# A change to a kernel

A Trainium2 kernel in raw Bass. Each change is traced through the code before it is run; then its result is given, and at the end why.

## The inputs

From the reference program:

~~~python
kernel_name = 'mk_vit_tower_postln_d1_tok_img1024_r4_bcb6dd'
~~~

The reference program's inputs, by name, type and shape:

~~~text
x: float32 [16, 3, 96, 96]
L0_tok_W: float32 [256, 768]
L0_tok_b: float32 [256]
L0_tok_cls_token: float32 [1, 1, 256]
L0_tok_pos_embedding: float32 [1, 37, 256]
L0_attn_ln1_g: float32 [256]
L0_attn_ln1_b: float32 [256]
L0_attn_ln2_g: float32 [256]
L0_attn_ln2_b: float32 [256]
L0_attn_q_U: float32 [256, 16, 48]
L0_attn_q_V: float32 [16, 48, 16]
L0_attn_q_b: float32 [16, 16]
L0_attn_k_U: float32 [256, 16, 48]
L0_attn_k_V: float32 [16, 48, 16]
L0_attn_k_b: float32 [16, 16]
L0_attn_v_U: float32 [256, 16, 48]
L0_attn_v_V: float32 [16, 48, 16]
L0_attn_v_b: float32 [16, 16]
L0_attn_out_U: float32 [256, 192]
L0_attn_out_V: float32 [192, 256]
L0_attn_out_b: float32 [256]
L0_attn_fc1_U: float32 [256, 128]
L0_attn_fc1_V: float32 [128, 1024]
L0_attn_fc1_b: float32 [1024]
L0_attn_fc2_U: float32 [1024, 128]
L0_attn_fc2_V: float32 [128, 256]
L0_attn_fc2_b: float32 [256]
L0_ffn_gate_w: float32 [15, 256]
L0_ffn_fc1_w: float32 [15, 512, 256]
L0_ffn_fc1_b: float32 [15, 512]
L0_ffn_geglu_mult: float32 [15, 256]
L0_ffn_fc2_w: float32 [15, 256, 256]
L0_ffn_fc2_b: float32 [15, 256]
L0_ffn_s_fc1_w: float32 [1024, 256]
L0_ffn_s_fc1_b: float32 [1024]
L0_ffn_s_geglu_mult: float32 [512]
L0_ffn_s_fc2_w: float32 [256, 512]
L0_ffn_s_fc2_b: float32 [256]
~~~

## The kernel

This version passes the check below. Parts that the changes do not touch are left out, as marked.

~~~python
from contextlib import ExitStack
import numpy as np
import concourse.bass as bass
from concourse import mybir
F32 = mybir.dt.float32
BF16 = mybir.dt.bfloat16
I32 = mybir.dt.int32
U32 = mybir.dt.uint32
ACT = mybir.ActivationFunctionType
ALU = mybir.AluOpType
AX = mybir.AxisListType
P = 128
B, CH, IMG, PATCH = 16, 3, 96, 16
NPATCH = (IMG // PATCH) ** 2
S = NPATCH + 1
T = B * S
NH = 2
HB = B // NH
HT = T // NH
HP = HB * NPATCH
D = 256
DC = D // P
KP = CH * PATCH * PATCH // P
EC = 256 + B * NPATCH
# ... lines 25 to 34 left out
E, TOPK, F, FS = 15, 3, 256, 512
NS = FS // F
NE = NS + E
FC = F // P
W1C, W2C = DC * 2 * F, FC * D
WC = W1C + W2C
SHARED_COLS = WC + 3 * FC
# ... lines 42 to 47 left out
PSLOT = (1, 2, 4, 5, 0, 3)
TT = 5
LAST = T - (TT - 1) * P
SQ = 32
NQ = P // SQ
QT = HT // NQ
TPAD = TT * P
EPS = 1e-5
OP_BANK = (0, 2)
HM_BANK, Z2_BANK, MO_BANK = 6, 4, 2
SUM_BANK = (6, 7, 5, 4, 3)
WARMS = 9
LOG_COLS = 32
NEWTON = 3
BIG = 3e38
TM = 64
PT = P // TM
NT = ((T * TOPK - E) // TM + E + PT - 1) // PT
NTT = NT * PT
SUMS = 32
PC = P // SUMS
KS = TOPK * SUMS
NSUM = (T + SUMS - 1) // SUMS
SUM_LAST = T - (NSUM - 1) * SUMS
YC = PC * (TT - 1)
# ... lines 73 to 78 stand in the diff
NXG = 6
NYS = 4
NAR = 4
ROWS_AHEAD = 4
LESS_TO = (3, 6, 9, E - 1)
SLOTS_END = 11
MULT_POOL, MULT_MLP = 5, 7
EARLY = 8
_v = 0
def _col(n):
    global _v
    _v += n
    return _v - n
C_TOKB, C_POS, C_CLS = _col(DC), _col(DC * S), _col(DC)
C_LN1G, C_LN1B, C_LN2G, C_LN2B = _col(DC), _col(DC), _col(DC), _col(DC)
C_QB, C_KB, C_VB = _col(DC), _col(DC), _col(DC)
C_FC1B, C_RES = _col(FIC), _col(2 * DC)
NVEC = _v
_v = 0
C_ID, C_BLK, C_GRP, C_CAUS, C_ROWS, C_HEAD = _col(P), _col(HR), _col(DC * G3), _col(S), _col(RB * 4), _col(H)
NCST = _v
_v = 0
C_TRI, C_IOTA, C_TILE, C_128E, C_CA = _col(P), _col(P), _col(NTT), _col(E), _col(E)
C_VALID, C_RESET, C_INV = _col(TT * E), _col(TT * E), _col(TOPK * TT)
C_PLACE, C_FIRST = _col(1), _col(TOPK * TT)
C_DST, C_DUMP = _col(TOPK * TT), _col(NT)
C_TILE_TM = _col(NT)
C_COL = _col(TOPK * TT)
NRTE = _v
def vit_tower_kernel(nc, embed, vecs, csts, vrows, ut, out_u, out_v, fc1_u, fc1_v, fc2_u, fc2_v,
                     gate, shared, experts, mults, bias1, rtes, b2, out, comb_dram, x_dram, y_dram):
    ctx = ExitStack()
    with ctx:
        def sb(name, shape, dt=F32):
            return ctx.enter_context(nc.sbuf_tensor(name, shape, dt))
        def sem(name):
            return ctx.enter_context(nc.semaphore(name))
        emb_mem = sb("embed_sb", [P, KP * EC])
        emb = emb_mem[:, :].rearrange("p (k n) -> p k n", k=KP)
        tw_sb, pt_sb = emb[:, :, 0:D], emb[:, :, D:EC]
        pt_mem, tw_mem = emb_mem[:, 0:KP * B * NPATCH], emb_mem[:, KP * B * NPATCH:KP * EC]
# ... lines 120 to 129 left out
        h0_mem = sb("h0", [P, DC * T])
        xn_mem = sb("xn", [P, DC * T])
        xn = xn_mem[:, :].rearrange("p (c t) -> p c t", c=DC)
        cT_mem = sb("cT", [P, DC * T])
        cT = cT_mem[:, :].rearrange("p (c t) -> p c t", c=DC)
        h1_mem = sb("h1", [P, DC * T])
        h1 = h1_mem[:, :].rearrange("p (c t) -> p c t", c=DC)
        hs = sb("hs", [P, DC, T])
        hs_mem = hs[:, :, :].rearrange("p c t -> p (c t)")
        wres = sb("wres", [P, E * WC])
        room = [EARLY * WC]
        def within(cols):
            at = room[0]
            room[0] += cols
            assert room[0] <= E * WC
            return wres[:, at:at + cols]
        attn_at = room[0]
        qT, kT, vT = (within(DC * T).rearrange("p (c t) -> p c t", c=DC) for _ in range(3))
# ... lines 148 to 150 left out
        ut_sb = wres[:, attn_at:attn_at + 3 * DC * RB * D].rearrange("p (i c b d) -> p i c b d", i=3, c=DC, b=RB)
        soft_mem = within(4 * H * S)
        wqkv = within(3 * DC * D).rearrange("p (i c d) -> p i c d", i=3, c=DC)
        h3 = sb("h3", [P, DC, T])
# ... lines 155 to 160 left out
        ln_mem = sb("ln_mem", [P, 2 * DC * T])
        xc, sq = (ln_mem[:, i * DC * T:(i + 1) * DC * T].rearrange("p (n c t) -> p n c t", n=NH, c=DC)
# ... lines 163 to 169 left out
        nw_i = sb("nw_i", [P, QT], I32)
        sd = sb("ln_sd", [P, NH, QT])
        rs = sb("ln_rs", [P, NH, QT])
        fill = sb("fill", [P, HT], BF16)
        qst = sb("qst", [P, 2, DC, 2 * S])
        dsc, prob = (soft_mem[:, i * 2 * H * S:(i + 1) * 2 * H * S].rearrange("p (a h s) -> p a h s", a=2, h=H)
                     for i in range(2))
        wT = soft_mem[:, 0:3 * DC * D].rearrange("p (i c d) -> p i c d", i=3, c=DC)
        mx = sb("mx", [P, 2, H])
        rsm = sb("rsm", [P, 2, H])
        pair_mem = sb("pair_mem", [P, NG * QROWS + 2 * H * DV])
        pT = [m.rearrange("p (g q) -> p g q", g=NG)
              for m in (pair_mem[0:G3 * S, 0:NG * QROWS], within(NG * QROWS)[0:G3 * S, :])]
        v3 = pair_mem[0:G3 * S, NG * QROWS:].rearrange("p (u h d) -> p u h d", u=2, h=H)
        cx_mem = sb("cx", [P, D])
        cx = cx_mem[:, :].rearrange("p (h d) -> p h d", h=H)
        f1u = sb("f1u", [P, DC, R_MLP])
        f1v = sb("f1v", [P, FI])
        f2u = sb("f2u", [P, FIC, R_MLP])
        f2v = sb("f2v", [P, D])
        gw = sb("gw", [P, DC, E])
        lg = sb("lg", [P, TT, LOG_COLS])
        top = sb("top", [P, TT, 8])
        rep = sb("rep", [P, TT, LOG_COLS])
        g1 = sb("g1", [P, TT])
# ... lines 195 to 201 stand in the diff
        mult = sb("mult", [P, E * FC])
        rte = sb("rte", [P, NRTE])
        tri_bf = sb("tri_bf", [P, P], BF16)
        ones_bf = sb("ones_bf", [P, P], BF16)
        zrow = sb("zrow", [P, D])
        mask = sb("mask", [P, TT + 1, E], BF16)
        rank = sb("rank", [P, TT * E])
        over = sb("over", [P, 5, E])
        over_i = sb("over_i", [P, E], I32)
        slot = sb("slot", [P, TT * E])
        jump = sb("jump", [P, TT * E])
        pick = pair_mem[:, 0:2 * TOPK * TT * E].rearrange("p (v q n) -> p v q n", v=2, q=TOPK)
        picked = sb("picked", [P, 2, TOPK * TT])
        pick_i = sb("pick_i", [P, TOPK * TT], I32)
        within_i = sb("within_i", [P, TOPK * TT], I32)
        low_bits = sb("low_bits", [P, TOPK * TT], I32)
        tm_t = sb("tm_t", [P, TOPK * TT])
        start_t = sb("start_t", [P, TOPK * TT])
        place = sb("place", [P, 2, TOPK * TT])
        upper = sb("upper", [P, TOPK * TT])
        owner_f = sb("owner_f", [P, NOVER])
        owner_i = sb("owner_i", [P, NOVER], I32)
        tab = sb("tab", [P, 3, NT])
        gather_i = sb("gather_i", [P, NT], U32)
        dest_i = sb("dest_i", [P, NT], U32)
        stats = sb("stats", [P, TT, 6])
        moments = sb("moments", [P, TT, 2])
        dev = sb("dev", [P, 3, TT])
        hm = pt_mem[:, 0:FIC * HT].rearrange("p (f t) -> p f t", f=FIC)
        z1 = tw_mem[:, 0:T].rearrange("p (n t) -> p n t", n=NH)
        z2 = tw_mem[:, T:2 * T].rearrange("p (n t) -> p n t", n=NH)
        xg = pt_mem[:, 0:NXG * D].rearrange("p (i d) -> p i d", i=NXG)
        hot = pt_mem[:, NXG * D:NXG * D + TOPK * TT * P // 2].bitcast(BF16).rearrange("p (q s) -> p q s", q=TOPK * TT)
        hot_mem = tw_mem[:, 0:(TOPK * TT * 5 * NT + 1) // 2].bitcast(BF16)
        hot_val = hot_mem[:, 0:TOPK * TT * 4 * NT].rearrange("p (q v i) -> p q v i", q=TOPK * TT, v=4)
# ... lines 237 to 243 stand in the diff
        owner = pt_mem[:, owner_at:owner_at + NOVER * E].rearrange("p (i e) -> p i e", e=E)
        a_sh = xn_mem[:, 0:3 * HT].rearrange("p (u t) -> p u t", u=3)
        a_late = h1_mem[:, 2 * F:2 * F + T]
        gel = h0_mem[:, 0:2 * HT].rearrange("p (j t) -> p j t", j=2)
        xT = cT_mem[:, 0:2 * D].rearrange("p (a c s) -> p a c s", a=2, c=DC)
        aT = cT_mem[:, 2 * D:4 * D].rearrange("p (a f s) -> p a f s", a=2, f=FC)
        gel_r = h1_mem[:, 0:2 * F].rearrange("p (a f) -> p a f", a=2)
        a_r = fac_mem[:, 0:NAR * F].rearrange("p (a f) -> p a f", a=NAR)
        rows_st = ln_mem[:, 0:TT * D].rearrange("p (t d) -> p t d", t=TT)
        ys = ln_mem[:, TT * D:(TT + NYS) * D].rearrange("p (i d) -> p i d", i=NYS)
        f2u_mem = f2u[:, :, :].rearrange("p f r -> p (f r)")
        h3_mem = h3[:, :, :].rearrange("p c t -> p (c t)")
        copy_w1 = [stage_mem[:, 0:W1C], stage_mem[:, WC:WC + W1C], pt_mem[:, NXG * D:NXG * D + W1C],
# ... lines 257 to 263 stand in the diff
            return wres[:, bass.ds(e * WC + W1C + f * D, D)]
        def column(i):
            return (i + NCOPY) % NT
        ps = ctx.enter_context(nc.psum_tensor("ps", [P, 8, 512], F32))
        ld_emb = [sem(f"ld_emb{k}") for k in range(KP)]
        ld_pt = sem("ld_pt")
        ld_cst, ld_vec, ld_out = sem("ld_cst"), sem("ld_vec"), sem("ld_out_w")
        ld_qkv = [sem(f"ld_qkv{i}") for i in range(3)]
        ld_vr, vx_done, spread_done = sem("ld_vr"), sem("vx_done"), sem("spread_done")
        ld_mlp = sem("ld_mlp")
        ld_sh = [sem(f"ld_sh{e}") for e in range(NS)]
        ld_w = [sem(f"ld_w{j}") for j in range(EARLY // 2)]
        ld_rte = sem("ld_rte")
        ld_xg = [sem(f"ld_xg{j}") for j in range(NXG)]
        ld_y = [sem(f"ld_y{t}") for t in range(TT - 1)]
        ld_c17, ld_copy = sem("ld_c17"), sem("ld_copy")
        st_comb, st_out, st_x = sem("st_comb"), sem("st_out"), sem("st_x")
        st_y = [sem(f"st_y{j}") for j in range(NYS)]
        init_done, tri_done = sem("init_done"), sem("tri_done")
        emb_mm, emb_done = sem("emb_mm"), sem("emb_done")
        cmp_mm, wt_out, wt_mm, cmp_done = sem("cmp_mm"), sem("wt_out"), sem("wt_mm"), sem("cmp_done")
        pr_mm, q_done, k_done, vt_done = sem("proj_mm"), sem("q_done"), sem("k_done"), sem("vt_done")
        staged, k1_staged, q_staged, v_staged = sem("staged"), sem("k1_staged"), sem("q_staged"), sem("v_staged")
        s_mm, s_max, s_cen, s_exp, s_rec = (sem(n) for n in ("s_mm", "s_max", "s_cen", "s_exp", "s_rec"))
        v_mm, v_done, tr_mm, tr_done = sem("v_mm"), sem("v_done"), sem("tr_mm"), sem("tr_done")
        pv_mm, cx_done, ct_mm, ct_done = sem("pv_mm"), sem("cx_done"), sem("ct_mm"), sem("ct_done")
# ... lines 290 to 301 left out
        mix_done, last_done, st_zero = sem("mix_done"), sem("last_done"), sem("st_zero")
# ... lines 303 to 307 left out
        at_mm, at_done, y2_mm, ys_done = sem("at_mm"), sem("at_done"), sem("y2_mm"), sem("ys_done")
# ... lines 309 to 325 left out
        def mm(o, w, x, start=True, stop=True):
            return nc.tensor.matmul(o, w, x, start=start, stop=stop)
# ... lines 328 to 330 left out
        def keys_block(eng, p, par, u, c):
            return eng.tensor_tensor(
                kblk[:, par, u, c],
                kT[:, c, bass.ds(p * (2 * S) + u * S, S)].unsqueeze(1).to_broadcast([P, HR, S]),
                cst[:, C_BLK:C_BLK + HR].unsqueeze(2).to_broadcast([P, HR, S]), ALU.mult)
        def after(eng, semaphore, count):
            if not (isinstance(count, int) and count == 0):
                eng.wait_ge(semaphore, count)
        def shared_units(unit):
            for k in range(2 * NS * FC):
                unit(k, k % 4, k // FC % NS, k // (NS * FC))
        def expert_here(eng, e):
            eng.wait_ge(ld_w[e // 2 % (EARLY // 2)], 32 * (e // EARLY) + (16 if e == E - 1 else 32))
        def row_of(e):
            j = e % ROWS_AHEAD
            if e < ROWS_AHEAD:
                return (hs_mem, h3_mem)[j // 2][:, j % 2 * 2 * F:(j % 2 + 1) * 2 * F]
            return fac_mem[:, j * 2 * F:(j + 1) * 2 * F]
        def less_first(pool, e):
            expert_here(pool, e)
            pool.wait_ge(ld_row[e % ROWS_AHEAD], 16 * (e // ROWS_AHEAD + 1))
            row = row_of(e)
            for c in range(DC):
                nc.gpsimd.tensor_tensor(w1(e, c), w1(e, c), row, ALU.subtract).then_inc(less_done, 1)
        def all_scaled(eng):
# ... lines 356 to 371 stand in the diff
        @block.sync
        def _(sp):
            sp.dma_start(tw_sb[:, 0], embed[:, 0, 0:D]).then_inc(ld_emb[0], 16)
            sp.dma_start(pt_sb[:, 0], embed[:, 0, D:EC]).then_inc(ld_pt, 16)
            for k in range(1, KP):
                sp.dma_start(emb[:, k], embed[:, k]).then_inc(ld_emb[k], 16)
            sp.dma_start(vec[:, :], vecs).then_inc(ld_vec, 16)
            sp.dma_start(cst[:, :], csts).then_inc(ld_cst, 16)
            sp.dma_start(fac_mem[:, 0:3 * DC * RB * DH], vrows).then_inc(ld_vr, 16)
            for i in range(3):
                sp.dma_start(wres[:, attn_at + i * DC * RB * D:attn_at + (i + 1) * DC * RB * D], ut[:, i]) \
                    .then_inc(ld_qkv[i], 16)
            sp.dma_start(ou_sb[:, :], out_u).then_inc(ld_out, 16)
            sp.dma_start(ov_sb[:, :], out_v).then_inc(ld_out, 16)
            sp.dma_start(f1u[:, :], fc1_u).then_inc(ld_mlp, 16)
            sp.dma_start(f1v[:, :], fc1_v).then_inc(ld_mlp, 16)
            sp.dma_start(f2u[:, :], fc2_u).then_inc(ld_mlp, 16)
            sp.dma_start(f2v[:, :], fc2_v).then_inc(ld_mlp, 16)
            sp.dma_start(gw[:, :], gate).then_inc(ld_mlp, 16)
            sp.dma_start(b2_sb[:, :], b2).then_inc(ld_mlp, 16)
            def load_expert(e):
                if e >= EARLY and e % 2 == 0:
                    expert_here(sp, e - EARLY)
                sp.dma_start(wres[:, e * WC:(e + 1) * WC], experts[e * P:(e + 1) * P, :]) \
                    .then_inc(ld_w[e // 2 % (EARLY // 2)], 16)
            def load_row(e):
                if e >= ROWS_AHEAD:
                    sp.wait_ge(less_done, DC * (e - ROWS_AHEAD + 1))
                sp.dma_start(row_of(e), experts[e * P:e * P + 1, 0:2 * F].to_broadcast([P, 2 * F])) \
# ... lines 401 to 404 left out
            for e in range(NS):
                sp.dma_start(stage[:, e], shared[:, e]).then_inc(ld_sh[e], 16)
# ... lines 407 to 414 left out
            for e in range(EARLY, E):
                load_expert(e)
                if EARLY + 2 <= e < EARLY + 5:
                    load_row(e - 3)
            for e in range(EARLY + 2, E):
                load_row(e)
            def store_rows(lo, hi):
                full = min(hi, TT - 1)
                sp.dma_start(x_dram[lo * P:full * P, :].rearrange("(t p) d -> p t d", p=P),
                             rows_st[:, lo:full]).then_inc(st_x, 16)
            sp.wait_ge(xr_out, 1)
            store_rows(0, 2)
            sp.wait_ge(xr_out, 2)
            store_rows(2, 4)
            sp.wait_ge(xr_out, 3)
            sp.dma_start(x_dram[(TT - 1) * P:T, :], rows_st[0:LAST, TT - 1]).then_inc(st_x, 16)
            sp.wait_ge(init_done, 7)
            lo = KS + SUM_LAST
            sp.dma_start(y_sums[lo:P, HELD - TOPK:HELD], zrow[0:P - lo, :].unsqueeze(1).to_broadcast([P - lo, TOPK, D])) \
                .then_inc(st_zero, 16)
            sp.wait_ge(less_done, DC * E)
            sp.dma_start(wres[0:1, :].rearrange("p (e n) -> p e n", e=E)[:, :, 0:2 * F],
                         bias1.rearrange("(o e) n -> o e n", o=1)).then_inc(ld_rte, 16)
            sp.wait_ge(comb_done, 2)
            for q in range(4):
# ... lines 440 to 446 stand in the diff
                e = sp.value_load(owner_i[0:1, NT + k:NT + k + 1], min_val=0, max_val=E - 1)
# ... lines 448 to 454 stand in the diff
            for i, t in enumerate(TILES_OUT):
                rows = P if t < TT - 1 else LAST
                if i < TT - 1:
                    sp.wait_ge(fin_out, i + 1)
                else:
                    sp.wait_ge(last_done, 1)
                sp.dma_start(out[t * P:t * P + rows, :], rows_st[0:rows, t]).then_inc(st_out, 16)
            sp.wait_ge(st_out, 16 * TT)
        @block.gpsimd
        def _(pool):
            def stage_keys(p, par):
                if not (isinstance(p, int) and p < 2):
                    pool.wait_ge(s_mm, p - 1)
                for u, c in ((0, 0), (0, 1)):
                    keys_block(nc.gpsimd, p, par, u, c).then_inc(staged, 1)
            def stage_values(p, par):
                if isinstance(p, int):
                    pool.wait_ge(vt_done, 2 if p < PAIRS // 2 else 4)
                if not (isinstance(p, int) and p < 2):
                    pool.wait_ge(v_mm, p - 1)
                for c in range(DC):
                    for u in range(2):
                        pool.tensor_tensor(
                            vst[:, par, c, u].rearrange("p (r s) -> p r s", r=G3),
                            vT[:, c, bass.ds(p * (2 * S) + u * S, S)].unsqueeze(1).to_broadcast([P, G3, S]),
                            cst[:, C_GRP + c * G3:C_GRP + (c + 1) * G3].unsqueeze(2).to_broadcast([P, G3, S]),
# ... lines 481 to 483 left out
            for b in range(RB):
                nc.gpsimd.tensor_tensor(
                    vx[:, :, b], vr_sb[:, :, b].unsqueeze(2).to_broadcast([P, 3 * DC, 4, DH]),
                    cst[:, C_ROWS + 4 * b:C_ROWS + 4 * b + 4].unsqueeze(1).unsqueeze(3).to_broadcast([P, 3 * DC, 4, DH]),
# ... lines 488 to 509 left out
            def shared_mult(e):
                pool.wait_ge(ld_sh[e], 16)
                times_mult(stage[:, e, W1C:WC], stage[:, e, WC + 2 * FC:WC + 3 * FC])
            def expert_mult(e):
                expert_here(pool, e)
                times_mult(wres[:, e * WC + W1C:(e + 1) * WC], mult[:, e * FC:(e + 1) * FC])
# ... lines 516 to 577 left out
        def _(act):
# ... lines 579 to 674 left out
            def expert_mult(e, f):
                expert_here(act, e)
                at = e * WC + W1C + f * D
                nc.scalar.activation(wres[:, at:at + D], wres[:, at:at + D], ACT.Copy,
# ... lines 679 to 697 left out
            def rows_out(r):
                act.wait_ge(xr_mm, r + 1)
                n = 2 if r < 2 else 1
                rows = P if r < 2 else LAST
# ... lines 702 to 705 left out
            def unit(k, u, e, n):
# ... lines 707 to 710 left out
                nc.scalar.activation(gel[:, j], ps[:, 4 + 2 * j, 0:HT], ACT.Gelu,
                                     bias=stage[:, e, WC + j:WC + j + 1]).then_inc(gel_done, 1)
# ... lines 713 to 728 left out
                act.wait_ge(f1_mm, i + 1)
                if i >= 2:
                    act.wait_ge(a_done, i - 1)
                nc.scalar.activation(gel_r[:, i % 2], ps[:, 4 + i % 2, F:2 * F], ACT.Gelu).then_inc(ge_done, 1)
            def tile_out(i):
                act.wait_ge(y2_mm, i + 1)
                if i >= NYS:
                    act.wait_ge(st_y[i % NYS], 16 * (i // NYS))
                nc.scalar.activation(ys[:, i % NYS], ps[:, i % 2, 0:D], ACT.Copy).then_inc(ys_done, 1)
            tile_in(0)
            tile_in(1)
            warm(ACT.Gelu)
            for j in range(0, NT - 1, 2):
                for i in range(j, j + 2):
                    gate(i)
                    if j == 0:
                        tile_in(i + 2)
                for i in range(j + 2, min(j + 4, NT)):
                    if j:
                        tile_in(i)
                for i in range(max(j - 4, 0), max(j - 2, 0)):
                    tile_out(i)
            tile_out(NT - 5)
            tile_out(NT - 4)
            gate(NT - 1)
# ... lines 754 to 759 stand in the diff
                act.wait_ge(fin, i + 1)
                nc.scalar.activation(dev[0:rows, 0, t:t + 1], moments[0:rows, t, 1:2], ACT.Sqrt,
                                     bias=eps_t[0:rows, 0:1]).then_inc(fin_sd, 1)
            def last_out(i):
                t = TILES_OUT[i]
                rows = P if t < TT - 1 else LAST
                act.wait_ge(fin_rs, 2 * i + 2)
                nc.scalar.activation(rows_st[0:rows, t], ps[0:rows, SUM_BANK[t], 0:D], ACT.Identity,
                                     bias=dev[0:rows, 2, t:t + 1], scale=dev[0:rows, 1, t:t + 1]).then_inc(fin_out, 1)
            for t in range(TT):
                last_sd(t)
                if t:
                    last_out(t - 1)
        @block.vector
        def _(dve):
            nc.vector.memset(fill[:, :], 0.0).then_inc(init_done, 1)
            nc.vector.memset(eps_t[:, :], EPS).then_inc(init_done, 1)
            nc.vector.memset(spr[:, :], 0.0).then_inc(spread_done, 1)
            nc.vector.memset(ones_d, 1.0 / D).then_inc(spread_done, 1)
            dve.wait_ge(spread_done, 1)
            for q in range(NQ):
                nc.vector.memset(spr[SQ * q:SQ * q + 1, q * P:(q + 1) * P], 1.0).then_inc(spread_done, 1)
            def centre_chunk(k):
                dve.wait_ge(ld_emb[k], 16)
                nc.vector.tensor_reduce(tw_sum[:, k:k + 1], tw_sb[:, k], AX.X, ALU.add).then_inc(tw_cen, 1)
                dve.wait_ge(tw_cen, 2 * k + 1)
                nc.vector.scalar_tensor_tensor(tw_sb[:, k], tw_sum[:, k:k + 1].to_broadcast([P, D]), -1.0 / D,
# ... lines 787 to 797 left out
            def place_biases():
                dve.wait_ge(ld_vec, 16)
                pos = vec[:, C_POS:C_POS + DC * S].rearrange("p (c s) -> p c s", c=DC)
                nc.vector.tensor_tensor(place_b[:, :, 1:S], pos[:, :, 1:S],
                                        vec[:, C_TOKB:C_TOKB + DC].unsqueeze(2).to_broadcast([P, DC, NPATCH]),
# ... lines 803 to 807 left out
            def centre_biases():
                dve.wait_ge(mean_mm, 1)
                nc.vector.tensor_tensor(place_b[:, :, :], place_b[:, :, :],
                                        ps[:, 6, 0:S + 2].unsqueeze(1).to_broadcast([P, DC, S + 2]),
# ... lines 812 to 818 left out
            nc.vector.tensor_copy(caus_bf[:, :].rearrange("p (h s) -> p h s", h=HC),
                                  cst[:, C_CAUS:C_CAUS + S].unsqueeze(1).to_broadcast([P, HC, S])).then_inc(init_done, 1)
# ... lines 821 to 824 left out
            for n in range(NH):
                nc.vector.tensor_copy(xc[:, n].rearrange("p c (b s) -> p c b s", b=HB)[:, :, :, 0],
                                      place_b[:, :, 0:1].to_broadcast([P, DC, HB])).then_inc(emb_done, 1)
            for n in range(NH):
                for c in range(DC):
                    dve.wait_ge(emb_mm, 2 * n + c + 1)
                    nc.vector.tensor_tensor(
                        by_image(xc[:, n, c])[:, :, 1:S],
                        ps[:, 2 * n + c, 0:HP].rearrange("p (b s) -> p b s", b=HB),
                        place_b[:, c, 1:S].unsqueeze(1).to_broadcast([P, HB, NPATCH]),
                        ALU.add).then_inc(emb_done, 1)
            def centre_weights():
# ... lines 837 to 841 left out
                nc.vector.scalar_tensor_tensor(
                    ov_sb[:, :, :], w_sum[0:RO, 0:2].unsqueeze(2).to_broadcast([RO, 2, D]), -1.0 / D, ov_sb[:, :, :],
                    ALU.mult, ALU.add).then_inc(w_cen, 1)
                dve.wait_ge(w_cen, 2)
                nc.vector.scalar_tensor_tensor(
                    f2v[:, :], w_sum[:, 2:3].to_broadcast([P, D]), -1.0 / D, f2v[:, :],
# ... lines 848 to 904 left out
            def centred(p, par):
# ... lines 906 to 908 left out
                nc.vector.tensor_tensor(
                    dsc[0:QROWS, par].rearrange("p (c h) s -> p c h s", c=DC), by_head(par),
                    mx[0:QROWS, par].rearrange("p (c h) -> p c h", c=DC).unsqueeze(3)
                    .to_broadcast([QROWS, DC, HC, S]), ALU.subtract).then_inc(s_cen, 1)
# ... lines 913 to 934 left out
            def context(p):
# ... lines 936 to 941 left out
                nc.vector.tensor_tensor(
                    cx[0:QROWS], sums[:, :, 0:DH],
                    rsm[0:QROWS, par].unsqueeze(2).to_broadcast([QROWS, H, DH]), ALU.mult).then_inc(cx_done, 1)
# ... lines 945 to 995 left out
            def select():
# ... lines 997 to 1002 left out
                nc.vector.memset(top[:, :, TOPK:8], BIG).then_inc(top_done, 1)
# ... lines 1004 to 1016 left out
            def softmax_start():
                link(nc.vector.tensor_tensor(lg[:, :, 0:E], lg[:, :, 0:E], top[:, :, 0:1].to_broadcast([P, TT, E]),
                                             ALU.subtract))
            def softmax_end():
# ... lines 1021 to 1025 left out
                link(nc.vector.tensor_tensor(lg[:, :, 0:E], lg[:, :, 0:E],
                                             g2[:, :].unsqueeze(2).to_broadcast([P, TT, E]), ALU.mult))
                dve.wait_ge(gt, 5)
                link(nc.vector.tensor_tensor(rep[:, :, 0:E], lg[:, :, 0:E], mask[:, 0:TT], ALU.mult))
            def weigh():
# ... lines 1031 to 1037 left out
                nc.vector.tensor_tensor(comb[:, :, NS:NE], rep[:, :, 0:E],
                                        g1[:, :].unsqueeze(2).to_broadcast([P, TT, E]), ALU.mult).then_inc(comb_done, 1)
# ... lines 1040 to 1042 left out
            def choose_weights():
                pick_of(1, comb[:, :, NS:NE])
                dve.wait_ge(rt, RT_END + TOPK)
                reduce_pick(1, pick_done)
            def pick_of(v, of):
                for q in range(TOPK):
# ... lines 1049 to 1056 left out
            def slots():
# ... lines 1058 to 1061 left out
                nc.vector.tensor_tensor(slot[:, :].rearrange("p (t e) -> p t e", t=TT),
                                        posn[:, 0:TT * E].rearrange("p (t e) -> p t e", t=TT),
                                        rte[:, C_128E:C_128E + E].unsqueeze(1).to_broadcast([P, TT, E]),
# ... lines 1065 to 1079 left out
                nc.vector.scalar_tensor_tensor(
                    jump[:, :].rearrange("p (t e) -> p t e", t=TT),
                    posn[:, 0:TT * E].rearrange("p (t e) -> p t e", t=TT), TM - 0.5,
                    far.unsqueeze(1).to_broadcast([P, TT, E]), ALU.is_gt, ALU.mult).then_inc(rt, 1)
# ... lines 1084 to 1087 left out
            def choose():
# ... lines 1089 to 1093 left out
                nc.vector.tensor_tensor(pick_i[:, :], picked[:, 0], rte[:, C_INV:C_INV + TOPK * TT],
# ... lines 1095 to 1107 left out
            nq = TOPK * TT
            def groups_hot():
                dve.wait_ge(rt, 21)
                nc.vector.tensor_tensor(hot_tile[:, :, :], place[:, 0].unsqueeze(2).to_broadcast([P, nq, NT]),
                                        rte[:, C_TILE_TM:C_TILE_TM + NT].unsqueeze(1).to_broadcast([P, nq, NT]),
# ... lines 1113 to 1116 left out
                for v, of in ((1, C_FIRST), (2, C_DST), (3, C_COL)):
                    nc.vector.tensor_tensor(hot_val[:, :, v], hot_tile[:, :, :],
                                            rte[:, of:of + nq].unsqueeze(2).to_broadcast([P, nq, NT]),
                                            ALU.mult).then_inc(rt, 1)
            def places_hot(k):
                nc.vector.tensor_tensor(hot[:, k * TT:(k + 1) * TT],
                                        place[:, 1, k * TT:(k + 1) * TT].unsqueeze(2).to_broadcast([P, TT, P]),
                                        rte[:, C_IOTA:C_IOTA + P].unsqueeze(1).to_broadcast([P, TT, P]),
                                        ALU.is_equal).then_inc(hot_done, 1)
            def owners():
                upto = over[:, 2]
                nc.vector.tensor_tensor(owner[:, :, :], upto.unsqueeze(1).to_broadcast([P, NOVER, E]),
                                        rte[:, C_TILE:C_TILE + NOVER].unsqueeze(2).to_broadcast([P, NOVER, E]),
# ... lines 1130 to 1135 left out
            def tables():
# ... lines 1137 to 1141 left out
                nc.vector.scalar_tensor_tensor(tab[:, 1], tabs[:, 0:NT], float(YC), tab[:, 1],
# ... lines 1143 to 1148 left out
            def routing(k):
# ... lines 1150 to 1157 left out
                if k == 4:
                    for q in range(TOPK):
# ... lines 1160 to 1165 left out
            def unit(k, u, e, n):
# ... lines 1167 to 1171 left out
                nc.vector.scalar_tensor_tensor(
                    a_sh[:, u] if u < 3 else a_late[:, n * HT:(n + 1) * HT], ps[:, 5 + 2 * j, 0:HT], stage[:, e, WC + FC + j:WC + FC + j + 1], gel[:, j],
# ... lines 1174 to 1191 left out
            def gated_in(i):
                dve.wait_ge(at_mm, i + 1)
                if i >= 2:
                    dve.wait_ge(y2_mm, i - 1)
                nc.vector.tensor_copy(aT[:, i % 2].rearrange("p f s -> p (f s)"),
                                      ps[:, 2 + i % 2, 0:F]).then_inc(at_done, 1)
            def mixing(j, k):
                rows = slice(SUMS * j, SUMS * (j + 1))
                nc.vector.tensor_tensor(
                    mix[SUMS * k:SUMS * (k + 1), j],
                    cst[rows, C_ID + SUMS * j:C_ID + SUMS * (j + 1)].unsqueeze(1).to_broadcast([SUMS, TT - 1, SUMS]),
                    picked[rows, 1, k * TT:(k + 1) * TT - 1].unsqueeze(2).to_broadcast([SUMS, TT - 1, SUMS]),
                    ALU.mult).then_inc(mix_done, 1)
            def mixing_last(j):
                rows = slice(SUMS * j, SUMS * (j + 1))
                nc.vector.tensor_tensor(
                    mix_last[:, j],
                    cst[rows, C_ID + SUMS * j:C_ID + SUMS * (j + 1)].unsqueeze(1).to_broadcast([SUMS, TOPK, SUMS]),
                    picked[rows, 1].rearrange("p (k t) -> p k t", t=TT)[:, :, TT - 1:TT].to_broadcast([SUMS, TOPK, SUMS]),
                    ALU.mult).then_inc(mix_done, 1)
            for j in range(0, NT - 1, 2):
# ... lines 1213 to 1223 left out
                if 4 <= j < 4 + 2 * PC:
                    for k in range(TOPK):
                        mixing((j - 4) // 2, k)
                if j == 4 + 2 * PC:
                    for k in range(NSUM - YC):
# ... lines 1229 to 1233 left out
            def last_norm(i):
                t = TILES_OUT[i]
                rows = P if t < TT - 1 else LAST
                dve.wait_ge(fin_mm, i + 1)
                nc.vector.bn_stats(stats[0:rows, t], ps[0:rows, SUM_BANK[t], 0:D]).then_inc(fin_st, 1)
                dve.wait_ge(fin_st, i + 1)
                nc.vector.bn_aggr(moments[0:rows, t], stats[0:rows, t]).then_inc(fin, 1)
            def last_scale(i):
                t = TILES_OUT[i]
                rows = P if t < TT - 1 else LAST
# ... lines 1244 to 1249 left out
                else:
                    nc.vector.tensor_scalar(rows_st[0:rows, t], ps[0:rows, SUM_BANK[t], 0:D], moments[0:rows, t, 0:1],
# ... lines 1252 to 1258 left out
        def _(pe):
            def keep_clock(bank, count):
                for _ in range(count):
                    mm(ps[:, bank, 0:HT], fill[:, 0:P], fill[:, :])
            def bias_means():
                pe.wait_ge(spread_done, 2)
                pe.wait_ge(place_done, 3)
                for c in range(DC):
                    last = mm(ps[:, 6, 0:S + 2], ones_d, place_b[:, c], c == 0, c == DC - 1)
                last.then_inc(mean_mm, 1)
            def var(ln, n):
                for c in range(DC):
                    pe.wait_ge(ln.sq, DC * n + c + 1)
                    for q in range(NQ):
                        last = mm(ps[SQ * q:SQ * (q + 1), ln.banks[n], VAR:VAR + QT], ones_d[:, 0:SQ],
                                  sq[:, n, c, q * QT:(q + 1) * QT], c == 0, c == DC - 1)
                last.then_inc(ln.var, 1)
            def spread(ln, n):
                pe.wait_ge(ln.rs, n + 1)
                for q in (0, 2, 1, 3):
                    rows, bank = slice(QB * (q // 2), QB * (q // 2 + 1)), ln.banks[n] + q // 2
                    last = mm(ps[:, bank, q % 2 * QT:(q % 2 + 1) * QT], spr[rows, q * P:(q + 1) * P], rs[rows, n])
                last.then_inc(ln.bc, 1)
            def compose(i):
# ... lines 1283 to 1285 left out
                for c in range(DC):
                    for k, (g, b) in enumerate(COMPOSE):
                        last = mm(ps[32 * g:32 * (g + 1), i, c * D:(c + 1) * D],
# ... lines 1289 to 1300 left out
            for k in range(KP):
# ... lines 1302 to 1306 left out
                for n in range(NH):
                    for c in range(DC):
                        last = mm(ps[:, 2 * n + c, 0:HP], tw_sb[:, k, c * P:(c + 1) * P],
# ... lines 1310 to 1322 left out
            def projection(g):
# ... lines 1324 to 1333 left out
                for k in range(DC):
                    last = mm(ps[:, PROJ_BANK[g], 0:HT], wqkv[:, i, k, c * P:(c + 1) * P],
# ... lines 1336 to 1343 left out
            def scores(p, par):
                for u in range(2):
                    for r in range(2):
                        mm(ps[QB * u:QB * u + S, 2 * par + r, 0:DC * HR * S],
                           ident_bf[QB * r:QB * r + S, :], caus_bf[QB * r:QB * r + S, :], True, False)
                for c in range(DC):
                    for u in range(2):
                        for r in range(2):
                            rows = slice(QB * r, QB * (r + 1))
                            last = mm(ps[QB * u:QB * u + S, 2 * par + r, c * HR * S:(c + 1) * HR * S],
# ... lines 1354 to 1372 left out
            for c in range(DC):
                for k in range(2):
                    last = mm(ps[:, 3, c * D:(c + 1) * D], ou_sb[:, k, c * P:(c + 1) * P],
# ... lines 1376 to 1393 left out
            for c in range(DC):
                last = mm(ps[:, 3, ZB_COL:ZB_COL + 1], f1u[:, c], vec[:, C_LN2B + c:C_LN2B + c + 1], c == 0, c == DC - 1)
            last.then_inc(cmp_mm, 1)
            def output_projection(n, c):
                for k in range(DC):
                    last = mm(ps[:, OP_BANK[n] + c, 0:HT], wo[:, k, c * P:(c + 1) * P],
                              cT[:, k, n * HT:(n + 1) * HT], k == 0, k == DC - 1)
                last.then_inc(op_mm, 1)
            def context_products(p):
# ... lines 1403 to 1407 left out
                for g in range(NG):
                    h, hh = sum(GROUPS[:g]), GROUPS[g]
                    for u in range(2):
                        last = mm(ps[QB * u:QB * u + S, 7, h * DV:(h + hh) * DV],
# ... lines 1412 to 1457 left out
            def first_low(n):
                pe.wait_ge(f1u_done, DC)
                pe.wait_ge(ln2.out, DC * (n + 1))
                for k in range(DC):
                    last = mm(ps[:, n, 0:HT], f1u[:, k], sq[:, n, k], k == 0, k == DC - 1)
                last.then_inc(z1_mm, 1)
            def hidden(g):
# ... lines 1465 to 1468 left out
                mm(ps[:, HM_BANK + g % 2, 0:HT], f1v[:, f * P:(f + 1) * P], z1[:, n]).then_inc(hm_mm, 1)
            def second_low(g):
                n, f = g // FIC, g % FIC
                pe.wait_ge(hm_done, g + 1)
                ins = mm(ps[:, Z2_BANK + n, 0:HT], f2u[:, f], hm[:, f], f == 0, f == FIC - 1)
                if f == FIC - 1:
                    ins.then_inc(z2_mm, 1)
            def mlp_out(n):
# ... lines 1477 to 1480 left out
                for c in range(DC):
                    mm(ps[:, MO_BANK + c, 0:HT], f2v[:, c * P:(c + 1) * P], z2[:, n]).then_inc(mo_mm, 1)
# ... lines 1483 to 1508 left out
            def logits():
                pe.wait_ge(ln3.aff, NH * DC)
                full = (TT - 1) * P
                for k in range(DC):
                    tokens = h3[:, k, 0:full].rearrange("p (t j r) -> p t j r", t=TT - 1, j=PC)
                    for j in range(PC):
                        mm(ps[SUMS * j:SUMS * j + E, 3, 0:(TT - 1) * SUMS].rearrange("p (t r) -> p t r", t=TT - 1),
                           gw[:, k], tokens[:, :, j], k == 0, k == DC - 1)
                for k in range(DC):
                    for j in range(NSUM - YC):
                        n = SUMS if j < NSUM - YC - 1 else SUM_LAST
                        last = mm(ps[SUMS * j:SUMS * j + E, 3, (TT - 1) * SUMS:(TT - 1) * SUMS + n],
                                  gw[:, k], h3[:, k, full + SUMS * j:full + SUMS * j + n], k == 0, k == DC - 1)
                last.then_inc(lg_mm, 1)
            def rows_transposed(src, r, bank, done):
                for t in range(2 * r, min(2 * r + 2, TT)):
                    rows = P if t < TT - 1 else LAST
# ... lines 1526 to 1529 left out
            def positions():
# ... lines 1531 to 1533 left out
                mm(o, tri_bf[:, :], mask[:, :, :], True, False)
                for t in range(TT):
                    last = mm(o[:, t + 1:], ones_bf[:, :], mask[:, t:t + 1].to_broadcast([P, TT - t, E]),
                              False, t == TT - 1)
                last.then_inc(pos_mm, 1)
            def slot_table():
                for q in range(TOPK * TT):
# ... lines 1541 to 1544 left out
                    last = mm(ps[:, 3, 0:4 * NT], hot[:, q],
                              hot_val[:, q].rearrange("p v i -> p (v i)"), q == 0, q == TOPK * TT - 1)
                last.then_inc(tab_mm, 1)
            def down(n, u):
# ... lines 1549 to 1552 left out
                for c in range(DC):
                    last = mm(ps[:, 2 * n + c, 0:HT], stage[:, e, W1C + j * D + c * P:W1C + j * D + (c + 1) * P],
                              a_sh[:, u], u == 0, u == 2)
                last.then_inc(y_mm, 1)
            def unit(k, u, e, n):
# ... lines 1558 to 1566 left out
                for which, done in ((1, g_mm), (0, x_mm)):
                    for c in range(DC):
# ... lines 1569 to 1571 left out
                        last = mm(ps[:, 4 + 2 * j + (1 - which), 0:HT], stage[:, e, col:col + P],
# ... lines 1573 to 1610 left out
            def weights_1(i, c):
                yield slice(0, TM), w1(lower[i], c)
                yield slice(TM, P), w1(i, c) if i < E else copy_w1[i - E][:, c * 2 * F:(c + 1) * 2 * F]
            def weights_2(i, f):
                yield slice(0, TM), w2(lower[i], f)
                yield slice(TM, P), w2(i, f) if i < E else copy_w2[i - E][:, f * D:(f + 1) * D]
            def first(i):
# ... lines 1618 to 1627 left out
                for c in range(DC):
                    for rows, weights in weights_1(i, c):
                        last = mm(ps[rows, 4 + i % 2, :], xT[:, i % 2, c, rows], weights, c == 0, c == DC - 1)
# ... lines 1631 to 1640 left out
            def second(i):
# ... lines 1642 to 1644 left out
                for f in range(FC):
                    for rows, weights in weights_2(i, f):
                        last = mm(ps[rows, i % 2, 0:D], aT[:, i % 2, f, rows], weights, f == 0, f == FC - 1)
                last.then_inc(y2_mm, 1)
                del lower[i]
            pe.wait_ge(own_done, 1)
            for i in range(2):
                lower_expert(i)
                tile_transposed(i)
            down(1, 2)
            for j in range(0, NT - 1, 2):
                for i in range(j, j + 2):
                    first(i)
                    if j == 0:
                        tile_transposed(i + 2)
                        lower_expert(i + 2)
                for i in range(j + 2, min(j + 4, NT)):
                    if j:
                        tile_transposed(i)
                        lower_expert(i)
                for i in range(max(j - 2, 0), j):
                    gated_transposed(i)
                for i in range(max(j - 4, 0), max(j - 2, 0)):
                    second(i)
            second(NT - 5)
            second(NT - 4)
            gated_transposed(NT - 3)
            gated_transposed(NT - 2)
            first(NT - 1)
            second(NT - 3)
# ... lines 1675 to 1692 stand in the diff
                for k in range(TOPK):
# ... lines 1694 to 1702 stand in the diff
                if t < TT - 1:
                    whole_sums(t)
                else:
                    last_sums(t)
def _features(a):
    a = np.asarray(a)
    a = np.moveaxis(a, -1, 0)
    a = a.reshape((a.shape[0] // P, P) + a.shape[1:])
    return np.ascontiguousarray(np.moveaxis(a, 0, 1))
def kernel(**inputs):
    import concourse.bacc as bacc
    from concourse.bass_utils import run_bass_kernel_spmd as run
    a = {k.replace("L0_", ""): np.asarray(v) for k, v in inputs.items()}
    f32 = np.float32
    arrays = {}
    g = IMG // PATCH
    x = a["x"].reshape(B, CH, g, PATCH, g, PATCH).transpose(0, 2, 4, 1, 3, 5).reshape(B * NPATCH, KP * P)
    arrays["embed"] = np.concatenate([_features(a["tok_W"]), _features(x)], axis=2)
    heads = np.arange(H).reshape(2, DC, HR).transpose(1, 0, 2).reshape(H)
    cols = [_features(a["tok_b"]), _features(a["tok_pos_embedding"][0]), _features(a["tok_cls_token"][0, 0]),
            _features(a["attn_ln1_g"]), _features(a["attn_ln1_b"]), _features(a["attn_ln2_g"]),
            _features(a["attn_ln2_b"]), _features(a["attn_q_b"].reshape(H, DH)[heads].reshape(D)),
            _features(a["attn_k_b"].reshape(H, DH)[heads].reshape(D)),
            _features(a["attn_v_b"].reshape(D)), _features(a["attn_fc1_b"]),
            np.stack([_features(a["attn_out_b"]), _features(a["attn_fc2_b"])], axis=2)]
    arrays["vecs"] = np.concatenate([c.reshape(P, -1) for c in cols], axis=1)
# ... lines 1729 to 1731 left out
    rows = ((P * block + p[:, :, None]) // R == 2 * block + np.arange(4)).reshape(P, RB * 4)
# ... lines 1733 to 1743 left out
    arrays["out_u"] = a["attn_out_U"].T.reshape(2, RO, D).transpose(1, 0, 2)
# ... lines 1745 to 1757 left out
    def weights(e):
        return [w1[e].T.reshape(DC, P, 2 * F).transpose(1, 0, 2).reshape(P, W1C),
                w2[e].T.reshape(FC, P, D).transpose(1, 0, 2).reshape(P, W2C)]
    def columns(v):
        return v.reshape(FC, P).T
    arrays["shared"] = np.stack([np.concatenate(
        weights(e) + [columns(b1[e][F:]), columns(b1[e][:F]), columns(mult[e])], axis=1) for e in range(NS)], axis=1)
    arrays["experts"] = np.concatenate([np.concatenate(weights(e), axis=1) for e in range(NS, NE)])
    arrays["mults"] = np.concatenate([columns(mult[e]) for e in range(NS, NE)], axis=1)
    arrays["bias1"] = b1[NS:]
    e_, q_ = np.arange(E), np.arange(TOPK * TT)
    token = (q_ % TT)[None, :] * P + p
    c_ = token // SUMS
    arrays["rtes"] = np.concatenate([
        p < np.arange(P)[None, :], np.tile(np.arange(P), (P, 1)), np.tile(np.arange(NTT), (P, 1)),
        np.tile(TM * (NOVER + e_), (P, 1)), np.tile(-TM * (NOVER + 1 + e_), (P, 1)),
        np.repeat(np.arange(TT)[None, :] * P + p < T, E, axis=1), np.tile(np.tile(e_ > 0, TT), (P, 1)),
        np.where(token < T, 0, 2 * NTT * TM), p % SUMS, P * (q_ % TT)[None, :] + p // SUMS * SUMS,
        np.where(c_ < YC, NT * P + SUMS * YC * (q_ // TT)[None, :], NT * P + KS * YC), P * np.arange(NT)[None, :] + p, np.tile(TM * np.arange(NT), (P, 1)),
        np.where(c_ < YC, c_, TOPK * (c_ - YC) + q_ // TT)], axis=1).astype(f32)
# ... lines 1778 to 1781 left out
    out = nc.dram_tensor("out", (T, D), F32, kind="ExternalOutput").ap()
    comb_dram = nc.dram_tensor("comb_dram", (NE, TPAD), F32, kind="Internal").ap()
    x_dram = nc.dram_tensor("x_dram", (T, D), F32, kind="Internal").ap()
    y_dram = nc.dram_tensor("y_dram", (YROWS, D), F32, kind="Internal").ap()
    vit_tower_kernel(nc, *args, out, comb_dram, x_dram, y_dram)
    r = run(nc, [arrays], core_ids=[0])
    return np.ascontiguousarray(r.results[0]["out"].reshape(B, S, D))
~~~

## The check

Each version is built for the chip and then run in the instruction-level simulator with its race detector on. The run must end, and the outputs must be finite and agree with the reference within bounds. A version can fail by a data race, a semaphore race, a deadlock, NaN or inf, wrong values, a read of memory that it has not written, or a refusal by the build. The simulator fills memory that was never written with NaN and refuses most reads of bytes that still belong to an earlier tile. The race detector takes semaphore waits and drains, with what follows from them, as order. Queue order serves between TensorE's matmuls and transposes, except in the row-tile case below; on another engine it does not order a compute instruction's write after an earlier compute instruction's read, whatever the distance. It also counts as data races, when nothing orders them, two engines on one PSUM bank and 32-partition quadrant, reads included; two matmuls from different row tiles of one tiling mode into one bank and quadrant; and two Pool instructions in which different Q7 cores both read or both write the same 16 partitions, the cores being counted from each operand's start partition. A wait on an engine's compute instruction covers its earlier compute instructions. Most reads of SBUF or PSUM bytes last written under another tensor's name are refused, padding included.

## Change 1, to the kernel above

~~~diff
--- before.py
+++ after.py
@@ -73,6 +73,7 @@
 YROWS = NT * P + P * YC
 TILES_OUT = (0, 1, 4, 2, 3)
 HELD = TOPK * (NSUM - YC)
+KB = KS + NE
 NCOPY = NT - E
 NOVER = NTT - E
 RT_END = 28
@@ -195,7 +196,7 @@
         g2 = sb("g2", [P, TT])
         comb = sb("comb", [P, TT, 32])
         combT = sb("combT", [P, TT, 32])
-        comb17 = sb("comb17", [NE, T])
+        comb17 = sb("comb17", [NE, LAST])
         b2_sb = sb("b2_sb", [NE, D])
         stage_mem = sb("stage", [P, NS * SHARED_COLS])
         stage = stage_mem[:, :].rearrange("p (e n) -> p e n", e=NS)
@@ -237,7 +238,8 @@
         hot_tile = hot_mem[:, TOPK * TT * 4 * NT:TOPK * TT * 5 * NT].rearrange("p (q i) -> p q i", q=TOPK * TT)
         mix_at = NXG * D + WC
         mix_end = mix_at + PC * (TT - 1) * SUMS
-        mix = emb_mem[0:KS, mix_at:mix_end].rearrange("p (j t s) -> p j t s", j=PC, t=TT - 1)
+        mix_rows = emb_mem[0:KB, mix_at:mix_end].rearrange("p (j t s) -> p j t s", j=PC, t=TT - 1)
+        mix = mix_rows[0:KS]
         mix_last = emb_mem[KS:P, mix_end:mix_end + PC * TOPK * SUMS].rearrange("p (j k s) -> p j k s", j=PC, k=TOPK)
         y_sums = y_dram[NT * P:YROWS, :].rearrange("(p c) d -> p c d", p=P)
         owner_at = NXG * D + TOPK * TT * P // 2
@@ -257,7 +259,7 @@
                    f1v[:, 0:W1C], xn_mem[:, 0:W1C], h0_mem[:, 0:W1C]]
         copy_w2 = [stage_mem[:, W1C:WC], h3_mem[:, W2C:2 * W2C], pt_mem[:, NXG * D + W1C:NXG * D + WC],
                    f2u_mem[:, 0:W2C], f2u_mem[:, W2C:2 * W2C], h3_mem[:, 0:W2C]]
-        yr = wres[:, 0:YC * D].rearrange("p (c d) -> p c d", c=YC)
+        yr = wres[:, 0:(YC + HELD) * D].rearrange("p (c d) -> p c d", c=YC + HELD)
         def w1(e, c):
             return wres[:, bass.ds(e * WC + c * 2 * F, 2 * F)]
         def w2(e, f):
@@ -356,16 +358,12 @@
             eng.wait_ge(scaled, FC * (NS + MULT_POOL))
             eng.wait_ge(scaled_a, FC * (E - MULT_POOL))
         def rows_written(eng):
+            eng.wait_ge(y2_mm, NT)
             for j in range(NYS):
                 eng.wait_ge(st_y[j], 16 * ((NT - 1 - j) // NYS + 1))
-            eng.wait_ge(y2_mm, NT)
         def read_rows(eng, t):
             cols = slice(PC * t, PC * (t + 1))
-            rows = P if cols.stop <= HELD else KS
-            eng.dma_start(yr[0:rows, cols], y_sums[0:rows, cols]).then_inc(ld_y[t], 16)
-            if cols.stop < HELD < cols.stop + PC:
-                rest = slice(cols.stop, HELD)
-                eng.dma_start(yr[KS:P, rest], y_sums[KS:P, rest]).then_inc(ld_y[t], 16)
+            eng.dma_start(yr[0:KS, cols], y_sums[0:KS, cols]).then_inc(ld_y[t], 16)
         PROJ_BANK = (4, 5, 6, 7, 0, 1, 6, 7, 4, 5, 6, 7)
         ZB_COL = 511
         block = ctx.enter_context(nc.Block())
@@ -440,7 +438,10 @@
                 rows = comb_dram.rearrange("e (t q c) -> e t q c", q=4, c=32)[:, :, q, :]
                 sp.dma_start(rows, combT[32 * q:32 * q + NE, :, :]).then_inc(st_comb, 16)
             sp.wait_ge(st_comb, 64)
-            sp.dma_start(comb17[:, :], comb_dram[:, 0:T]).then_inc(ld_c17, 16)
+            sp.dma_start(comb17[:, :], comb_dram[:, (TT - 1) * P:T]).then_inc(ld_c17, 16)
+            for j in range(PC):
+                sp.dma_start(mix_rows[KS:KB, j], comb_dram[:, 0:(TT - 1) * P].rearrange("e (t j s) -> e t j s", t=TT - 1, j=PC)[:, :, j]) \
+                    .then_inc(ld_c17, 16)
             sp.wait_ge(own_done, 1)
             all_scaled(sp)
             for k in range(NCOPY):
@@ -448,7 +449,8 @@
                 sp.wait_ge(f1_mm, 2 * k + 1)
                 sp.dma_start(copy_w1[k], wres[:, bass.ds(e * WC, W1C)]).then_inc(ld_copy, 16)
                 sp.dma_start(copy_w2[k], wres[:, bass.ds(e * WC + W1C, W2C)]).then_inc(ld_copy, 16)
-            sp.wait_ge(st_zero, 16)
+            sp.wait_ge(y2_mm, NT)
+            sp.dma_start(yr[KS:KB, 0:YC], b2_sb[:, :].unsqueeze(1).to_broadcast([NE, YC, D])).then_inc(ld_c17, 16)
             rows_written(sp)
             for t in range(TT - 1):
                 read_rows(nc.sync, t)
@@ -754,6 +756,9 @@
             for i in range(NT - 3, NT):
                 tile_out(i)
             warm(ACT.Sqrt)
+            act.wait_ge(st_zero, 16)
+            rows_written(act)
+            act.dma_start(yr[KS:P, YC:YC + HELD], y_sums[KS:P, 0:HELD]).then_inc(ld_y[1], 16)
             def last_sd(i):
                 t = TILES_OUT[i]
                 rows = P if t < TT - 1 else LAST
@@ -1675,18 +1680,19 @@
             gated_transposed(NT - 1)
             second(NT - 2)
             second(NT - 1)
-            pe.wait_ge(ld_c17, 16)
             for t in range(TT):
                 rows = P if t < TT - 1 else LAST
                 o = ps[0:rows, SUM_BANK[t], 0:D]
-                mm(o, comb17[:, t * P:t * P + rows], b2_sb[:, :], True, False)
+                mm(o, a_late[:, t * P:t * P + rows], stage[:, 1, W1C + D:WC], True, False)
+                if t == TT - 1:
+                    pe.wait_ge(ld_c17, 16 * (PC + 1))
+                    mm(o, comb17[:, :], b2_sb[:, :], False, False)
                 for c in range(DC):
                     mm(o[:, c * P:(c + 1) * P], hs[:, c, t * P:t * P + rows], ident, False, False)
-                mm(o, a_late[:, t * P:t * P + rows], stage[:, 1, W1C + D:WC], False, False)
             def whole_sums(t):
                 pe.wait_ge(ld_y[t], 32 if t == 1 else 16)
                 for j in range(PC):
-                    last = mm(ps[SUMS * j:SUMS * (j + 1), SUM_BANK[t], 0:D], mix[:, j, t], yr[0:KS, PC * t + j],
+                    last = mm(ps[SUMS * j:SUMS * (j + 1), SUM_BANK[t], 0:D], mix_rows[:, j, t], yr[0:KB, PC * t + j],
                               False, True)
                 last.then_inc(fin_mm, 1)
             def last_sums(t):
@@ -1694,9 +1700,10 @@
                     for j in range(NSUM - YC):
                         rows = SUMS if j < NSUM - YC - 1 else SUM_LAST
                         last = mm(ps[SUMS * j:SUMS * j + rows, SUM_BANK[t], 0:D], mix_last[0:rows, j, k, 0:rows],
-                                  yr[KS:KS + rows, TOPK * j + k], False, k == TOPK - 1)
+                                  yr[KS:KS + rows, YC + TOPK * j + k], False, k == TOPK - 1)
                 last.then_inc(fin_mm, 1)
             pe.wait_ge(mix_done, TOPK * PC + NSUM - YC)
+            pe.wait_ge(ld_c17, 16 * (PC + 2))
             for i, t in enumerate(TILES_OUT):
                 if i == 1:
                     keep_clock(2, 2)
~~~

### Trace

1. The diff, in order.
- `KB = KS + NE` is added.
- `comb17` shrinks to `[NE, LAST]`.
- `mix_rows` covers `emb_mem[0:KB, mix_at:mix_end]`, and `mix` becomes its first KS rows.
- `yr` grows to `YC + HELD` columns of D.
- `rows_written` waits on `y2_mm` first. `read_rows` loads only rows 0:KS.
- SP: `comb17` takes the last tokens, PC new DMAs fill `mix_rows[KS:KB]`, and one more DMA fills `yr[KS:KB, 0:YC]` from `b2_sb`. All increment `ld_c17`. The `st_zero` wait leaves SP.
- ACT: `st_zero` wait, `rows_written`, and a DMA into `yr[KS:P, YC:YC+HELD]` on `ld_y[1]`.
- PE: the early `ld_c17` wait goes, `a_late` opens each sum bank, `comb17` is used only at t = 4 behind `ld_c17 >= 16*(PC+1)`, `whole_sums` contracts over KB rows, `last_sums` shifts by YC, and `ld_c17 >= 16*(PC+2)` precedes the sums.

2. Constants. T = 592, LAST = 80, NE = 17, KS = 96, KB = 113, PC = 4, YC = 16. NSUM = 19, HELD = 9, NT = (27 + 15 + 1)//2 = 21, SUM_LAST = 16. `yr` needs 25*256 = 6400 columns and `wres` has 15*1536 = 23040. Space shrinks through `comb17`. Bounds hold.

3. Shapes of the new DMAs. `comb_dram[:, 0:512]` as `e (t j s)` with t = 4, j = 4 gives s = 32; slice j is [17, 4, 32]. `mix_rows[KS:KB, j]` is [17, 4, 32]. For j = 0, t = 0 the columns are tokens 0..31; for j = 2, t = 1 tokens 192..223; for j = 3, t = 3 tokens 480..511. `whole_sums` puts the same tokens on rows 32j..32j+31 of tile t. The partition stays in dim 0. The `b2_sb` broadcast is [17, 16, 256] into `yr[96:113, 0:16]`, and a source may repeat. This is legal, and the product is comb times b2 as before.

4. Does the wider contraction read unwritten rows? Rows 0..95 of `mix_rows` come from `mixing`, rows 96..112 from the four DMAs. Rows 0..95 of `yr` come from `read_rows`, rows 96..112 from the b2 DMA. `mix_last` lies on rows 96..127 but from column `mix_end` on. Both operands start at partition 0. All 113 rows have a writer.

5. Does the held part still arrive? ACT loads rows 96..127, columns 16..24, from `y_sums[KS:P, 0:HELD]`, after `st_zero >= 16` and `rows_written`. `last_sums` reads `yr[96:96+rows, 16+3j+k]`: j = 0, k = 0 gives column 16, and j = 2, k = 2 gives column 24. `TILES_OUT` is 0, 1, 4, so `ld_y[1] >= 32` is passed before tile 4. The count 32 is one SP DMA plus the ACT one, every increment this semaphore gets, so it cannot be met short. It closes.

6. Do the `wres` overwrites meet late readers? The b2 DMA touches columns 0..4095 behind `y2_mm >= 21`, and the ACT DMA touches columns 4096..6399 behind the same wait in `rows_written`. The last expert matmul is `second(20)`, whose increment is the 21st, and PE matmuls complete in order. No printed reader is left open.

7. PSUM accumulation. `mm(o, a_late..., True, False)` opens bank `SUM_BANK[t]` over all rows and 256 columns; the `hs` identity products and the sums then add. For t = 4 `comb17` adds with start False on 80 rows. The Trainium skill's PSUM page says a first matmul clears the bits of its bank and quadrants and later ones accumulate; only the first has start here. The values stay the same.

8. Are the early `mix_rows` DMAs safe over older contents? `mix_at` = 1536 + 1536 = 3072 and `mix_end` = 3584. `pt_mem` ends at 6*576 = 3456, so columns 3456..3583 are the start of `tw_mem`, where `hot_val` lives. SP issues these DMAs after `comb_done >= 2` and `st_comb >= 64`, but before `own_done`. `groups_hot` writes `hot_val` and `slot_table` reads it. Whether `weigh` runs after `tables` is decided in lines left out. `choose_weights` comes after `rt` 28, but that does not place `weigh`. This remains a possible data race that the printed lines do not settle.

9. The `ld_c17` counts. The DMAs in program order are `comb17` (16), four `mix_rows` slices (64, total 80), then the b2 one (total 96). The waits are 80 at t = 4 and 96 before the sums. The 96 takes all six and closes. Can the 80 be met by a different set?

10. Between the fifth and sixth DMA SP executes `wait_ge(own_done, 1)`, `all_scaled`, the `f1_mm` waits and `wait_ge(y2_mm, NT)`. None of these is on `ld_c17`, and no printed line elsewhere waits for the first five before `y2_mm` reaches 21. PE's only earlier `ld_c17` wait is removed by the diff. DVE `mixing` writes other rows and has no wait on it.

11. `second(20)` brings `y2_mm` to 21. SP may then issue the b2 DMA while PE runs the opening matmuls of tiles 0..3 and comes to `pe.wait_ge(ld_c17, 80)`. The sixth DMA's 16 increments are thus concurrent with that wait. Four complete DMAs plus the sixth make 64 + 16 = 80 with `comb17` still in flight, as far as order goes.

12. Would queue order save it? All six are on SP's queue. The Trainium skill's DMA page says completion is not FIFO per issuing engine, and that two DMAs in flight sharing one semaphore let a later one's early completions fill the count. In time the first five finish long before, but nothing makes that an order. `load_expert` in the passing code waits for 32 before it adds a second round to the same `ld_w`; that guard is missing here. The wait at 80 can be met by different increments.

13. Weighing. Shapes, accumulation, held rows and `wres` reuse close. The overlap with `hot_val` rests on unseen lines. The wait for 80 on `ld_c17`, with a sixth DMA's increments unordered against it, stands on printed lines whatever the timing. The forecast is a semaphore race reported at that wait, with a data race over `hot_val` as the second possibility.

Verdict before the run: it fails with a semaphore race (chance of passing: 17 in 100).

### Result

The version failed with a semaphore race.

~~~text
SemaphoreRace: PE (I-3759) waits for semaphore $134 ld_c17 >= 80, which can be met by SP (I-140) (incremented it to 16), SP (I-141) (incremented it to 32), SP (I-142) (incremented it to 48), SP (I-143) (incremented it to 64), SP (I-144) (incremented it to 80) and also by SP (I-141) (incremented it to 32), SP (I-142) (incremented it to 48), SP (I-143) (incremented it to 64), SP (I-144) (incremented it to 80), SP (I-293) (incremented it to 96): on hardware the wait may pass after either.
~~~

## Trying a fix

Steps 10 to 12 found this: I-140 is `comb17`, I-141 to I-144 the `mix_rows` slices, I-293 the b2 DMA. Ordering I-293 after the first 80 closes it; an SP wait does so without a new semaphore. `ld_y[1]` is waited at its total.

~~~diff
--- before.py
+++ after.py
@@ -451,4 +451,5 @@
                 sp.dma_start(copy_w2[k], wres[:, bass.ds(e * WC + W1C, W2C)]).then_inc(ld_copy, 16)
             sp.wait_ge(y2_mm, NT)
+            sp.wait_ge(ld_c17, 16 * (PC + 1))
             sp.dma_start(yr[KS:KB, 0:YC], b2_sb[:, :].unsqueeze(1).to_broadcast([NE, YC, D])).then_inc(ld_c17, 16)
             rows_written(sp)
~~~

SP issues the sixth DMA only after all five earlier ones have landed, so its increment follows those that PE's wait for 80 counts. The wait for 96 still takes all six. SP's new wait depends only on DMAs it issued earlier, so no cycle arises and no space total changes. The remaining risk is step 8: the slice j = 3 covers columns 3456 to 3583, where `hot_val` begins, and the order against `slot_table` rests on left-out lines. Chance of passing: 79 in 100.

The patched version passed the check.

The pass confirms the cause: with the one added wait, 80 can be met only by the first five DMAs, and 96 takes all six. It is a cure, and every part of the change stays; what goes is any overlap of the b2 DMA with those five. The doubt over `hot_val`, which rested on left-out lines, brought no report in this run; the patched version was not run on a chip.

## Why change 1 failed

For a wait for at least a count, an increment that it did not count is safe when ordered after the wait or after the increments counted; the sixth DMA's was ordered after neither. Before the change one DMA raised `ld_c17`, and PE waited for its whole total.

The Trainium skill's DMA page adds that HWDGE posts the increments of unused engines at issue. With 17 partitions each DMA likely runs on one engine, so 15 increments come at issue.

The trace in hindsight. The forecast was right, and by the true cause. Steps 9 to 12 decided it, and they hold. Step 8 rested on left-out lines for the possible race over `hot_val`. The patched version keeps those `mix_rows` DMAs at the same place and columns and passed, so the race detector found nothing there; that doubt is settled for the simulator only. The closings of steps 4 to 7 on the written rows, the held part, the `wres` reuse and the accumulation also agree with that pass.

To carry over. When a wait takes less than the total that its semaphore reaches, check that each increment it does not count is ordered after that wait or after the increments it counts, directly or through other waits. Otherwise an uncounted increment can stand in for a counted one.
